# A change to a kernel

A Trainium2 kernel in Tile for eight cores. Each change is traced through the code before it is run; then its result is given, and at the end why.

## The inputs

From the reference program:

~~~python
kernel_name = 'mk_perceiver_d1_seqx_r2_0fbcc1'
~~~

The reference program's inputs, by name, type and shape, before any split over the cores:

~~~text
x: bfloat16 [1, 256, 512]
ctx_1024: bfloat16 [1, 25088, 512]
L0_xattn_Wk: bfloat16 [512, 512]
L0_xattn_Wv: bfloat16 [512, 512]
L0_xattn_bv: bfloat16 [512]
L0_xattn_Wq: bfloat16 [512, 512]
L0_xattn_bq: bfloat16 [512]
L0_xattn_Wo: bfloat16 [512, 512]
L0_xattn_bo: bfloat16 [512]
L0_attn_W1: bfloat16 [512, 512]
L0_attn_W2: bfloat16 [512, 512]
L0_attn_bias: bfloat16 [512]
L0_attn_embeddings_table: bfloat16 [21, 512]
L0_ffn_router_w: bfloat16 [8, 512]
L0_ffn_expert_bias: bfloat16 [8]
L0_ffn_w1: bfloat16 [8, 1024, 512]
L0_ffn_w3: bfloat16 [8, 1024, 512]
L0_ffn_w2: bfloat16 [8, 512, 1024]
L0_ffn_sw1: bfloat16 [2, 1024, 512]
L0_ffn_sw3: bfloat16 [2, 1024, 512]
L0_ffn_sw2: bfloat16 [2, 512, 1024]
~~~

## The kernel

This version passes the check below. Parts that the changes do not touch are left out, as marked.

~~~python
import numpy as np
from concourse import mybir
import concourse.bass as bass
from concourse.masks import make_identity
BF = mybir.dt.bfloat16
F = mybir.dt.float32
U = mybir.dt.uint32
I32 = mybir.dt.int32
AF = mybir.ActivationFunctionType
ALU = mybir.AluOpType
AX = mybir.AxisListType
ENG = mybir.EngineType
G8 = [list(range(8))]
EIGHT = ("core_a", "core_b", "hbm")
EPS = 1e-5
KEYS = 3136
SCALE = 512.0 ** -0.5
OP, STAGE = 0, 1
W = 36
def input_shard_spec():
    return {
        "ctx_1024": (None, EIGHT, None),
        "L0_xattn_Wo": (EIGHT, None),
        "L0_xattn_bo": (EIGHT,),
        "L0_ffn_w1": (None, EIGHT, None),
        "L0_ffn_w3": (None, EIGHT, None),
        "L0_ffn_w2": (None, None, EIGHT),
        "L0_ffn_sw1": (None, EIGHT, None),
        "L0_ffn_sw3": (None, EIGHT, None),
        "L0_ffn_sw2": (None, None, EIGHT),
    }
def _tables():
    t = np.zeros((8, 128, W + 256), np.float32)
    for r in range(8):
        t[r, :, 0:W] = (16 * r - 20 + np.arange(W) >= 0)[None, :]
        for f in range(64):
            d = 64 * r + f
            h, j, two = d // 256, (d % 256) // 2, d % 2
            t[r, j, W + (2 * h + two) * 64 + f] = 1.0
    return t
def kernel(tc, ins, outs):
    nc = tc.nc
    x = ins["x"]
    ctx = ins["ctx_1024"]
    out = outs[0]
    tab = nc.inline_tensor(_tables(), name="rank_tables")
    V, A, T, P_ = nc.vector, nc.scalar, nc.tensor, nc.gpsimd
    SY = mybir.DependencyInfo(mybir.DependencyClass.Sync, mybir.DependencyReason.DATA)
    def after(dma, on):
        tc.add_manual_dep(dma.ins, on.ins.name, SY, reason="keep the DMA queues short for an exchange")
    with (
        tc.sbuf_pool(name="c", bufs=1) as cp,
        tc.psum_pool(name="s", bufs=5) as ps,
        tc.psum_pool(name="o", bufs=2) as po,
        tc.psum_pool(name="m", bufs=1) as pm,
        tc.manual_schedule(),
    ):
        def sb(shape, dt, name, bufs=1):
            return cp.tile(shape, dt, name=name, bufs=bufs)
        def st():
            return ps.tile([128, 512], F, name="s")
        def mt():
            return pm.tile([128, 512], F, name="m")
        def bcopy(dst, src):
            V.tensor_scalar(dst.bitcast(U), src.bitcast(U), 0, None, op0=ALU.bitwise_or)
        def acopy(dst, src):
            A.copy(dst.bitcast(BF), src.bitcast(BF))
        def hcopy(dst, src):
            bcopy(dst[:, 0:256], src[:, 0:256])
            acopy(dst[:, 256:512], src[:, 256:512])
        wqs = ins["L0_xattn_Wq"][:, :].rearrange("(c p) d -> p c d", p=128)
        wq = [sb([128, 4, 256], BF, f"wq{h}") for h in range(2)]
        A.dma_start(out=wq[0][:], in_=wqs[:, :, 0:256])
        A.dma_start(out=wq[1][:, 0:2, :], in_=wqs[:, 0:2, 256:512])
        brow = sb([2, 512], BF, "brow")
        A.dma_start(out=brow[0:1, :], in_=ins["L0_xattn_bq"][:].unsqueeze(0))
        A.dma_start(out=wq[1][:, 2:4, :], in_=wqs[:, 2:4, 256:512])
        A.dma_start(out=brow[1:2, :], in_=ins["L0_xattn_bv"][:].unsqueeze(0))
        busy = sb([128, 512], BF, "busy")
        V.memset(busy[:], 1.0)
        warmup = [po.tile([128, 512], F, name="o")[:]]
        def keep_clock(n):
            for _ in range(n):
                T.matmul(warmup[0], lhsT=busy[:, 0:128], rhs=busy[:], start=True, stop=True)
        keep_clock(6)
        idb = sb([128, 128], BF, "idb")
        make_identity(nc, idb[:])
        idf = sb([128, 128], F, "idf")
        make_identity(nc, idf[:])
        mean_w = sb([128, 128], BF, "mean_w")
        V.memset(mean_w[:], 1.0 / 512.0)
        ones = sb([128, 128], F, "ones")
        V.memset(ones[:], 1.0)
        onesb = sb([128, 128], BF, "onesb")
        V.memset(onesb[:], 1.0)
        mhalf = sb([32, 1], F, "mhalf")
        V.memset(mhalf[:], -0.5)
        ebz = sb([128, 8], BF, "ebz")
        V.memset(ebz[:], 0.0)
        ct = sb([128, 512], BF, "ctxt")
        V.memset(ct[:], 0.0)
        bvb = sb([128, 4, 128], BF, "bvb")
        V.memset(bvb[:], 0.0)
        wo = sb([128, 512], BF, "wo")
        V.memset(wo[:], 0.0)
        bo = sb([128, 64], BF, "bo")
        V.memset(bo[:], 0.0)
        pr = sb([128, 2, 3328], BF, "pr")
        V.memset(pr[:, :, KEYS:], 0.0)
        warm = sb([1, 8], F, "warm")
        V.memset(warm[:], 1.0)
        A.activation(warm[:, 0:1], warm[:, 1:2], AF.Exp)
        iot = sb([128, 8], F, "iot")
        for e in range(8):
            P_.memset(iot[:, e : e + 1], float(e))
        pid = nc.sync.partition_id()
        xo = sb([32, 512], BF, "xo")
        nc.sync.dma_start(out=xo[:], in_=x[0, bass.ds(pid * 32, 32), :])
        cs = []
        def load_ctx(t):
            c = sb([128, 1024], BF, f"ctx{t}")
            cs.append(c)
            return nc.sync.dma_start(
                out=c[:], in_=ctx[0, 256 * t : 256 * t + 256, :].rearrange("(p two) d -> p (two d)", two=2)
            )
        load_ctx(0)
        wk = sb([128, 4, 512], BF, "wk")
        nc.sync.dma_start(out=wk[:], in_=ins["L0_xattn_Wk"][:, :].rearrange("(c p) d -> p c d", p=128))
        nc.sync.dma_start(out=ct[0:64, :], in_=ctx[0, 3072:3136, :])
        for t in range(1, 3):
            load_ctx(t)
        nc.sync.dma_start(out=wo[0:64, :], in_=ins["L0_xattn_Wo"][:, :])
        c3 = sb([128, 1024], BF, "ctx3")
        cs.append(c3)
        src3 = ctx[0, 768:1024, :].rearrange("(p two) d -> p two d", two=2)
        def load_half(two):
            return nc.sync.dma_start(out=c3[:, 512 * two : 512 * two + 512], in_=src3[:, two, :])
        load_half(0)
        cT, cP = {}, {}
        def ctx_transpose(t, halves=(0, 1)):
            if 0 in halves:
                if t % 2 == 0:
                    cT[t // 2] = sb([128, 2, 512], F, "k4", 8)
                cP[t] = st()
            dst = cT[t // 2][:, t % 2, :]
            pt = cP[t]
            for two in halves:
                for h in range(2):
                    o = (2 * h + two) * 128
                    T.transpose(
                        pt[:, o : o + 128], cs[t][:, two * 512 + 256 * h : two * 512 + 256 * h + 256].bitcast(F), idf[:]
                    )
            if 1 in halves:
                (bcopy if t % 2 else acopy)(dst, pt[:])
        stt = sb([32, 6], F, "stt")
        mv = sb([32, 2], F, "mv")
        V.bn_stats(stt[:], xo[:])
        V.bn_aggr(mv[:], stt[:])
        rs0 = sb([32, 1], F, "rs0")
        ve0 = sb([32, 1], F, "ve0")
        V.tensor_scalar(ve0[:], mv[:, 1:2], EPS, None, op0=ALU.add)
        P_.tensor_tensor(rs0[:], ve0[:], mhalf[:], op=ALU.pow)
        xn = sb([32, 512], BF, "xn")
        wqT = sb([128, 2, 512], F, "wqT")
        def wq_transpose(h, eng):
            pt = st()
            for c in range(4):
                T.transpose(pt[:, c * 128 : c * 128 + 128], wq[h][:, c, :].bitcast(F), idf[:])
            eng(wqT[:, h, :], pt[:])
        wq_transpose(0, acopy)
        pt = st()
        ptb = pt[:].bitcast(BF)
        for c in range(4):
            T.transpose(ptb[:, c * 2 : c * 2 + 2], brow[:, c * 128 : c * 128 + 128], idb[0:2, 0:2])
        bcol = sb([128, 4, 2], F, "bcol")
        A.copy(bcol[:], ptb[:, 0:8].rearrange("p (c k) -> p c k", k=2))
        V.tensor_scalar(xn[:], xo[:], mv[:, 0:1], rs0[:, 0:1], op0=ALU.subtract, op1=ALU.mult)
        wq_transpose(1, bcopy)
        wqTb = wqT[:].bitcast(BF).rearrange("p h (e two) -> p h e two", two=2)
        pt = st()
        ptb = pt[:].bitcast(BF)
        for ci in range(4):
            h, two = ci // 2, ci % 2
            T.transpose(ptb[:, ci * 32 : ci * 32 + 32], xn[:, 256 * h + two : 256 * h + 256 : 2], idb[0:32, 0:32])
        xnT = sb([128, 4, 32], BF, "xnT")
        A.copy(xnT[:], ptb[:, 0:128].rearrange("p (c t) -> p c t", c=4))
        ctx_transpose(0)
        pq = mt()
        for m in range(4):
            for ci in range(4):
                h, two = ci // 2, ci % 2
                T.matmul(
                    pq[:, m * 32 : m * 32 + 32],
                    lhsT=wqTb[:, h, m * 128 : m * 128 + 128, two],
                    rhs=xnT[:, ci, :],
                    start=(ci == 0),
                    stop=(ci == 3),
                )
        qpT = sb([128, 4, 32], BF, "qpT")
        V.tensor_tensor(
            qpT[:],
            pq[:, 0:128].rearrange("p (m t) -> p m t", m=4),
            bcol[:, 0:4, 0:1].to_broadcast([128, 4, 32]),
            op=ALU.add,
        )
        V.tensor_copy(bvb[:, :, 0], bcol[:, :, 1])
        keep_clock(1)
        pq2 = mt()
        for ci in range(4):
            h, two = ci // 2, ci % 2
            for m in range(4):
                T.matmul(
                    pq2[:, ci * 32 : ci * 32 + 32],
                    lhsT=wk[:, m, 256 * h + two : 256 * h + 256 : 2],
                    rhs=qpT[:, m, :],
                    start=(m == 0),
                    stop=(m == 3),
                )
        qk_own = sb([128, 32, 4], BF, "qk_own")
        qk_ready = V.tensor_scalar(
            qk_own[:].rearrange("p t c -> p c t"), pq2[:, 0:128].rearrange("p (c t) -> p c t", c=4), SCALE, None, op0=ALU.mult
        )
        ctT = sb([128, 2, 128], F, "ctT")
        pt = st()
        for h in range(2):
            T.transpose(pt[:, 128 * h : 128 * h + 128], ct[:, 256 * h : 256 * h + 256].bitcast(F), idf[:])
        acopy(ctT[:].rearrange("j h k -> j (h k)"), pt[:, 0:256])
        qk = sb([128, 8, 32, 4], BF, "qk")
        with tc.collective(replica_groups=G8, shared_outs=[qk[:]], sems=1) as cc:
            (r,) = cc.sems
            inc = cc.remote_dma_broadcast_einops(
                qk[:].rearrange("p r t c -> p r (t c)"), qk_own[:].rearrange("p t c -> p (t c)"), remote_sem=r,
                repeat="R p f -> S p R f",
            )
            cc.wait_inc(r, inc, acquire=[qk[:]])
        qkv = qk[:].rearrange("p r t c -> p (r t) c")
        after(load_half(1), qk_ready)
        for t in range(4, 12):
            load_ctx(t)
        xw = []
        for g in range(2):
            w = sb([W, 512], BF, f"xw{g}")
            if g == 0:
                nc.sync.dma_start(out=w[0:4, :], in_=x[0, bass.ds(((pid * 4 + 59) % 64) * 4, 4), :])
                nc.sync.dma_start(out=w[4:20, :], in_=x[0, bass.ds(((pid + 15) % 16) * 16, 16), :])
                nc.sync.dma_start(out=w[20:36, :], in_=x[0, bass.ds(pid * 16, 16), :])
            else:
                nc.sync.dma_start(out=w[:], in_=x[0, bass.ds(pid * 16 + 108, W), :])
            xw.append(w)
        ew = sb([30, 512], BF, "ew")
        nc.sync.dma_start(out=ew[0:21, :], in_=ins["L0_attn_embeddings_table"][:, :])
        nc.sync.dma_start(out=ew[21:22, :], in_=ins["L0_attn_bias"][:].unsqueeze(0))
        nc.sync.dma_start(out=ew[22:30, :], in_=ins["L0_ffn_router_w"][:, :])
        rt = sb([128, W + 256], F, "rt")
        nc.sync.dma_start(out=rt[:], in_=tab[bass.ds(pid, 1), :, :].rearrange("o p f -> p (o f)"))
        wv = sb([128, 4, 512], BF, "wv")
        nc.sync.dma_start(out=wv[:], in_=ins["L0_xattn_Wv"][:, :].rearrange("(c p) d -> p c d", p=128))
        nc.sync.dma_start(out=bo[0:1, :], in_=ins["L0_xattn_bo"][:].unsqueeze(0))
        nc.sync.dma_start(out=ebz[0:1, :], in_=ins["L0_ffn_expert_bias"][:].unsqueeze(0))
        UO = [4, 0, 1, 2, 3]
        w13n, w2n = {}, {}
        def load_moe(u):
            w = sb([128, 2, 2, 512], BF, f"w13_{u}")
            first = None
            for k, (nm_, snm) in enumerate((("L0_ffn_w1", "L0_ffn_sw1"), ("L0_ffn_w3", "L0_ffn_sw3"))):
                src = ins[snm][0:2, :, :] if u == 4 else ins[nm_][2 * u : 2 * u + 2, :, :]
                d = nc.sync.dma_start(out=w[:, k], in_=src.rearrange("e p d -> p e d"))
                first = first or d
            w13n[u] = w
            w = sb([128, 4, 2, 128], BF, f"w2_{u}")
            src = ins["L0_ffn_sw2"][0:2, :, :] if u == 4 else ins["L0_ffn_w2"][2 * u : 2 * u + 2, :, :]
            for e in range(2):
                nc.sync.dma_start(out=w[:, :, e, :], in_=src[e].rearrange("(p i) k -> p i k", i=4))
            w2n[u] = w
            return first
        load_moe(4)
        load_moe(0)
        wa = []
        def rows_transpose():
            pt = mt()
            ptb = pt[:].bitcast(BF)
            for ci in range(4):
                h, two = ci // 2, ci % 2
                T.transpose(ptb[:, ci * 32 : ci * 32 + 30], ew[:, 256 * h + two : 256 * h + 256 : 2], idb[0:30, 0:30])
            A.copy(ewT[:], ptb[:, 0:128].rearrange("p (c k) -> p c k", c=4)[:, :, 0:30])
        ewT = sb([128, 4, 30], BF, "ewT")
        rwT = ewT[:, :, 22:30]
# ... lines 288 to 290 left out
        ls = sb([128, 2, 8], F, "ls")
        def softmax_part(b, i, s_ap, k0, n, mid=None):
            if i == 0:
                V.tensor_reduce(nm[:, b, 0:1], s_ap, axis=AX.X, op=ALU.max, negate=True)
            else:
                V.tensor_reduce(cm[:, b, i : i + 1], s_ap, axis=AX.X, op=ALU.max, negate=True)
                V.tensor_tensor(nm[:, b, i : i + 1], nm[:, b, i - 1 : i], cm[:, b, i : i + 1], op=ALU.min)
            if mid:
                mid()
            A.activation(
                pr[:, b, k0 : k0 + n], s_ap, AF.Exp, bias=nm[:, b, i : i + 1], accum_out=ls[:, b, i : i + 1]
            )
        def scores(b, i, before=None, mid=None):
            s = st()
            for t in range(2):
                v = cT[i][:, t, :].bitcast(BF).rearrange("j (h two p d) -> j h p two d", h=2, two=2, d=2)
                for ci in range(4):
                    T.matmul(
                        s[:, t * 256 : t * 256 + 256].rearrange("q (p two) -> q p two", two=2),
                        lhsT=qkv[:, 128 * b : 128 * b + 128, ci],
                        rhs=v[:, ci // 2, :, :, ci % 2],
                        start=(ci == 0),
                        stop=(ci == 3),
                    )
            if before:
                before()
            softmax_part(b, i + 1, s[:], 512 * i, 512, mid)
        fs = sb([128, 2, 8], F, "fs")
        fl = sb([128, 2, 8], F, "fl")
        stat = [sb([128, 2], F, f"stat{b}") for b in range(2)]
        def factors(b):
            A.activation(fs[:, b, 0:7], nm[:, b, 0:7], AF.Exp, bias=nm[:, b, 6:7], scale=-1.0)
        def stats(b):
            V.tensor_copy(stat[b][:, 0:1], nm[:, b, 6:7])
            return V.scalar_tensor_tensor(
                fl[:, b, 0:7], fs[:, b, 0:7], 1.0, ls[:, b, 0:7], op0=ALU.mult, op1=ALU.mult,
                accum_out=stat[b][:, 1:2],
            )
        def rescale(b, eng, chunks=(1, 2, 3, 4, 5, 0)):
            for i in chunks:
                k0, n = (3072, 64) if i == 0 else (512 * (i - 1), 512)
                eng.tensor_scalar(pr[:, b, k0 : k0 + n], pr[:, b, k0 : k0 + n], fs[:, b, i : i + 1], None, op0=ALU.mult)
        ctx_transpose(1)
        ctx_transpose(2)
        pt = mt()
        ptb = pt[:].bitcast(BF)
        for m in range(4):
            T.transpose(ptb[:, m * 128 : m * 128 + 128], wo[:, m * 128 : m * 128 + 128], idb[:])
        woT = sb([128, 4, 64], BF, "woT")
        V.tensor_copy(woT[:], ptb[:, 0:512].rearrange("p (m o) -> p m o", m=4)[:, :, 0:64])
        ctx_transpose(3, (0,))
        s = st()
        v = ctT[:].bitcast(BF).rearrange("j h (k d) -> j h k d", d=2)
        for b in range(2):
            for ci in range(4):
                T.matmul(
                    s[:, b * 64 : b * 64 + 64],
                    lhsT=qkv[:, 128 * b : 128 * b + 128, ci],
                    rhs=v[:, ci // 2, 0:64, ci % 2],
                    start=(ci == 0),
                    stop=(ci == 3),
                )
        for b in range(2):
            softmax_part(b, 0, s[:, b * 64 : b * 64 + 64], 3072, 64)
        for i in range(5):
            scores(0, i, lambda: ctx_transpose(2 * i + 3, (0, 1) if i else (1,)), (lambda: ctx_transpose(2 * i + 4)) if i < 4 else rows_transpose)
        scores(0, 5, mid=lambda: factors(0))
        gbc = [None, None]
        gws = [None, None]
        def stats_exchange(b):
            alls = sb([128, 9, 2], F, f"alls{b}")
            with tc.collective(replica_groups=G8, shared_outs=[alls[:, 0:8]], sems=1) as cc:
                (r,) = cc.sems
                inc = cc.remote_dma_broadcast_einops(alls[:, 0:8], stat[b][:], remote_sem=r, repeat="R p f -> S p R f")
                cc.wait_inc(r, inc, acquire=[alls[:, 0:8]])
            return alls
        def stats_max(b, alls):
            gm = sb([128, 1], F, f"gm{b}")
            ge = sb([128, 9], F, f"ge{b}")
            V.tensor_copy(alls[:, 8, :], stat[b][:])
            V.tensor_reduce(gm[:], alls[:, 0:8, 0], axis=AX.X, op=ALU.min)
            A.activation(ge[:], alls[:, :, 0], AF.Exp, bias=gm[:], scale=-1.0)
            return ge
        def stats_global(b, alls, ge):
            gl = sb([128, 8], F, f"gl{b}")
            lt = sb([128, 1], F, f"lt{b}")
            gw = sb([128, 128], F, f"gw{b}")
            V.scalar_tensor_tensor(
                gl[:], ge[:, 0:8], 1.0, alls[:, 0:8, 1], op0=ALU.mult, op1=ALU.mult, accum_out=lt[:]
            )
            yield OP
            V.reciprocal(lt[:], lt[:])
            yield OP
# ... lines 384 to 386 left out
        def stats_spread(b):
            pg = mt()
            T.matmul(pg[:, 0:128], lhsT=gws[b][:], rhs=idf[:], start=True, stop=True)
            g = sb([128, 128], F, f"gbc{b}")
            V.tensor_copy(g[:], pg[:, 0:128])
            gbc[b] = g
# ... lines 393 to 395 left out
        def window_transpose():
            pt = st()
            ptb = pt[:].bitcast(BF).rearrange("p (g f) -> p g f", g=2)
            for g in range(2):
                for ci in range(4):
                    h, two = ci // 2, ci % 2
                    T.transpose(ptb[:, g, ci * W : ci * W + W], xw[g][:, 256 * h + two : 256 * h + 256 : 2], idb[0:W, 0:W])
            src = [ptb[:, g, 0 : 4 * W].rearrange("p (c t) -> p c t", c=4) for g in range(2)]
            yield
            A.copy(xwT[1][:], src[1])
            V.tensor_tensor(xwT[0][:], src[0], rt[:, 0:W].unsqueeze(1).to_broadcast([128, 4, W]), op=ALU.mult)
            yield
        OT = []
        for g in range(2):
            OT.append(sb([128, 148, 4], BF, f"OT{g}"))
        P_.memset(OT[0][:, 0:20, :], 0.0)
        prf = pr[:].bitcast(F)
        pTs, oo, ob = [{}, {}], [], []
        def p_transpose_part(b, g, eng):
            if g == 0:
                if b == 0:
                    o = po.tile([128, 512], F, name="o")
                    oo.append([o[:, 128 * c : 128 * c + 128] for c in range(4)])
                else:
                    o = [po.tile([128, 512], F, name="o") for _ in range(2)]
                    oo.append([o[c // 2][:, 128 * (c % 2) : 128 * (c % 2) + 128] for c in range(4)])
                ob.append(o)
            pt = st()
            if g == 3:
                pT = sb([128, 1, 128], BF, "pT3", 2)
                pTs[b][g] = pT[:].unsqueeze(3)
                T.transpose(pt[:, 0:64].bitcast(BF), pr[:, b, 3072:3200], idb[:])
                eng(pT[:].bitcast(F).rearrange("p t q -> p (t q)"), pt[:, 0:64])
                return
            pT = sb([128, 4, 128], F, f"pT{g}", 2)
            pTs[b][g] = (pT[:].bitcast(BF).rearrange("p t (q two) -> p t q two", two=2))
            for k in range(4):
                t = 4 * g + k
                T.transpose(pt[:, k * 128 : k * 128 + 128], prf[:, b, 128 * t : 128 * t + 128], idf[:])
            eng(pT[:].rearrange("p t q -> p (t q)"), pt[:])
        KG = [range(0, 4), range(4, 8), range(8, 12), range(12, 13)]
        def o_group(b, g, cs_=range(4)):
            for c in cs_:
                for t in KG[g]:
                    for two in range(2 if t < 12 else 1):
                        src = cs[t] if t < 12 else ct
                        T.matmul(
                            oo[b][c],
                            lhsT=src[:, two * 512 + 128 * c : two * 512 + 128 * c + 128],
                            rhs=pTs[b][g][:, t - KG[g][0], :, two],
                            start=(g == 0 and c in ((0,), (0, 2))[b] and t == 0 and two == 0), stop=(g == (3, 1)[b]),
                            skip_group_check=True,
                        )
        def o_evac(b, h=0):
            n = 2 if b else 4
            src = ob[1][h][:, 0:256] if b else ob[0][:]
            V.tensor_tensor(
                OT[b][:, 20:148, 2 * h : 2 * h + n].rearrange("p t c -> p c t"),
                src.rearrange("p (c t) -> p c t", c=n),
                gbc[b].unsqueeze(1).to_broadcast([128, n, 128]),
                op=ALU.mult,
            )
        w13T, w2T = {}, {}
        copier = [acopy]
        def fillers():
            for i, u in enumerate(UO):
                dst = sb([128, 2, 512], F, "k4", 8)
                for k in range(2):
                    pt = st()
                    for h in range(2):
                        for e in range(2):
                            o = (2 * h + e) * 128
                            T.transpose(pt[:, o : o + 128], w13n[u][:, k, e, 256 * h : 256 * h + 256].bitcast(F), idf[:])
                    copier[0](dst[:, k, :], pt[:])
                    if k == 1:
                        w13T[u] = dst[:].bitcast(BF).rearrange(
# ... lines 472 to 474 left out
                if i % 2 == 0:
                    w2t = sb([128, 2, 512], F, "k4", 8)
                pt = st()
                for k in range(4):
                    T.transpose(
                        pt[:, k * 128 : k * 128 + 128], w2n[u][:, k].rearrange("p e k -> p (e k)").bitcast(F), idf[:]
                    )
                copier[0](w2t[:, i % 2, :], pt[:])
                w2T[u] = w2t[:, i % 2, :].bitcast(BF).rearrange("k (d s) -> k d s", s=2)
                yield
        fill = fillers()
        def FA(n=1):
            copier[0] = acopy
            for _ in range(n):
                next(fill, None)
        pending = []
        def FD(n=1):
            copier[0] = lambda dst, src: pending.append((dst, src))
            for _ in range(n):
                next(fill, None)
        def flush(n=4):
            while pending and n:
                acopy(*pending.pop(0))
                n -= 1
        def FV(n=1):
            copier[0] = bcopy
            for _ in range(n):
                next(fill, None)
        rescale(0, V, (1, 2))
        stats(0)
        alls0 = stats_exchange(0)
        scores(1, 0)
        def first_group():
            p_transpose_part(0, 0, bcopy)
            rescale(0, V, (3, 4))
        scores(1, 1, first_group)
        rescale(0, P_, (5, 0))
        pw = mt()
        for c in range(4):
            for m in range(4):
# ... lines 515 to 518 left out
        for m in range(4):
            T.matmul(pw[:, 256:320], lhsT=bvb[:, m, :], rhs=woT[:, m, :], start=(m == 0), stop=False)
        T.matmul(pw[:, 256:320], lhsT=idb[:], rhs=bo[:], start=False, stop=True)
        vo_own = sb([128, 5, 64], BF, "vo_own")
        vo_ready = A.copy(vo_own[:], pw[:, 0:320].rearrange("p (c o) -> p c o", c=5))
        for nm_ in ("L0_attn_W1", "L0_attn_W2"):
            w = sb([128, 4, 512], BF, nm_)
            for h in range(2):
                d = nc.sync.dma_start(
                    out=w[:, 2 * h : 2 * h + 2, :],
                    in_=ins[nm_][256 * h : 256 * h + 256, :].rearrange("(j two) o -> j two o", two=2),
                )
                if not wa and h == 0:
                    after(d, vo_ready)
            wa.append(w)
        vo = sb([128, 5, 8, 64], BF, "vo")
        with tc.collective(replica_groups=G8, shared_outs=[vo[:]], sems=1) as cc:
            (r,) = cc.sems
            inc = cc.remote_dma_broadcast_einops(vo[:], vo_own[:], remote_sem=r, repeat="R p c o -> S p c R o")
            cc.wait_inc(r, inc, acquire=[vo[:]])
        vov = vo[:].rearrange("p c r o -> p c (r o)")
        P_.tensor_copy(rtb[:], rt[:])
        for k in range(20):
            P_.tensor_copy(etR[:, :, k : k + 1], ewT[:, :, 20 - k : 21 - k])
        window = window_transpose()
        next(window)
        o_group(0, 0, (0, 1))
        p_transpose_part(0, 1, bcopy)
        next(window)
        o_group(0, 0, (2, 3))
        p_transpose_part(0, 2, acopy)
        o_group(0, 1, (0, 1))
        p_transpose_part(0, 3, bcopy)
        o_group(0, 1, (2, 3))
        for _ in stats_global(0, alls0, stats_max(0, alls0)):
# ... lines 554 to 559 left out
        def squares(xa, n, tag):
            sq = sb([128, 4, 2, n], BF, f"sq{tag}")
            V.tensor_copy(sq[:, :, 0, :], xa)
            V.tensor_tensor(sq[:, :, 1, :], xa, xa, op=ALU.mult)
            return sq
        def moments(sq, n, pst):
            for ci in range(4):
                T.matmul(
                    pst[:, 0 : 2 * n], lhsT=mean_w[:], rhs=sq[:, ci].rearrange("p k t -> p (k t)"),
                    start=(ci == 0), stop=(ci == 3),
                )
            return pst
        def moment(sq, k, n, pst):
            for ci in range(4):
                T.matmul(
                    pst[:, k * n : k * n + n], lhsT=mean_w[:], rhs=sq[:, ci, k, :], start=(ci == 0), stop=(ci == 3)
                )
        def normalize(xa, sq, n, xnout, tag, pst):
            late = tag[1] == "1"
            if not late:
                moments(sq, n, pst)
            else:
                moment(sq, 0, n, pst)
            mm = sb([128, n], F, f"mm{tag}")
# ... lines 584 to 589 left out
            if late:
                pst = po.tile([128, 512], F, name="o")
                moment(sq, 1, n, pst)
            V.tensor_tensor(va[:], pst[:, n : 2 * n], va[:], op=ALU.subtract)
            (P_ if late else V).tensor_tensor(
                xc[:], xa, mm[:].unsqueeze(1).to_broadcast([128, 4, n]), op=ALU.subtract
            )
            yield OP
            V.tensor_scalar(va[:], va[:], 0.0, EPS, op0=ALU.max, op1=ALU.add)
            yield OP
            v = va[:]
# ... lines 601 to 603 left out
            z = sb([128, n], F, f"rs{tag}")
            V.tensor_scalar(y[:].bitcast(I32), v.bitcast(I32), -0.5, float(0x5F3759DF), op0=ALU.mult, op1=ALU.add)
            if late:
                xcy = sb([128, 4, n], F, f"xcy{tag}")
                P_.tensor_tensor(xcy[:], xc[:], y[:].unsqueeze(1).to_broadcast([128, 4, n]), op=ALU.mult)
            yield OP
            V.tensor_tensor(a[:], y[:], y[:], op=ALU.mult)
            yield OP
            if late:
                kk = 0.375 ** 0.5
                V.scalar_tensor_tensor(a[:], a[:], kk, v, op0=ALU.mult, op1=ALU.mult)
                yield OP
                V.scalar_tensor_tensor(q[:], a[:], -10.0 / 3.0 * kk, a[:], op0=ALU.add, op1=ALU.mult)
                yield OP
                V.scalar_tensor_tensor(
                    xnout, q[:].unsqueeze(1).to_broadcast([128, 4, n]), 1.875, xcy[:], op0=ALU.add, op1=ALU.mult
                )
                yield OP
                return
            V.tensor_tensor(a[:], a[:], v, op=ALU.mult)
            yield OP
            V.scalar_tensor_tensor(q[:], a[:], -10.0 / 3.0, a[:], op0=ALU.add, op1=ALU.mult)
            yield OP
            V.scalar_tensor_tensor(z[:], q[:], 5.0, y[:], op0=ALU.add, op1=ALU.mult)
            yield OP
            V.scalar_tensor_tensor(
                xnout, xc[:], 0.375, z[:].unsqueeze(1).to_broadcast([128, 4, n]), op0=ALU.mult, op1=ALU.mult
            )
            yield OP
        def run(g):
            while next(g, STAGE) != STAGE:
                pass
        def both(*gs):
            gs = list(gs)
            while gs:
                gs = [g for g in gs if next(g, STAGE) != STAGE]
        xgs = [None, None]
        def chain(g):
            Os = sb([128, W, 4], BF, f"Os{g}")
            otv = OT[g][:].rearrange("p t c -> p (t c)")
            win = bass.AP(otv.tensor, otv.offset, [list(otv.ap[0]), [64, 8], [1, 4 * W]])
            with tc.collective(replica_groups=G8, shared_outs=[Os[:]], shared_ins=[OT[g][:]], sems=1) as cc:
                (r,) = cc.sems
                inc = cc.remote_dma_broadcast_einops(
                    Os[:].rearrange("p t c -> p (t c)"), win, remote_sem=r, reduce="R p S f -> S p f", op=ALU.add
                )
                cc.wait_inc(r, inc, acquire=[Os[:]], acquire_for_writing=[OT[g][:]])
            yield STAGE
            mask = rtb[:, 0:W] if g == 0 else onesb[:, 0:W]
            px = st()
            for mi in range(4):
                h, two = mi // 2, mi % 2
# ... lines 656 to 660 left out
                T.matmul(
                    px[:, mi * W : mi * W + W], lhsT=vov[:, 4, 256 * h + two : 256 * h + 256 : 2], rhs=mask,
                    start=False, stop=True,
                )
            x1 = sb([128, 4, W], F, f"x1{g}")
# ... lines 666 to 685 left out
            def proj(w, wt, src):
                for mi in range(4):
                    h, two = mi // 2, mi % 2
                    for ci in range(4):
                        T.matmul(
                            p2[:, mi * 16 : mi * 16 + 16],
                            lhsT=wt[:, ci, 256 * h + two : 256 * h + 256 : 2],
                            rhs=src[:, ci, :],
                            start=(w == 0 and mi == 0 and ci == 0),
                            stop=(w == 1 and ci == 3),
                            skip_group_check=True,
                        )
# ... lines 698 to 709 left out
            with tc.collective(replica_groups=G8, shared_outs=[xg[:]], sems=1) as cc:
# ... lines 711 to 714 left out
                )
                cc.wait_inc(r, inc, acquire=[xg[:]])
            yield STAGE
        ys = [None, None]
# ... lines 719 to 753 left out
        def act_split(g, u, gts, sgs, cb, hh):
            for s2 in range(2):
                sc = sb([128, 128], BF, "scs", 2)
                V.tensor_tensor(sc[:], sgs[s2][:], cb[:, u, :], op=ALU.mult)
                yield OP
                V.tensor_tensor(hh[:, s2, :], gts[s2][:, 128:256], sc[:], op=ALU.mult)
                yield OP
# ... lines 761 to 774 left out
        def hidden():
            return sb([128, 2, 128], BF, "hh", 6)
        def down(g, u, hh, only=None):
            order = [(s2, n) for s2 in range(2) for n in range(2) if only in (None, s2)]
            if g == 1 and u == 3:
                order.sort(key=lambda sn: sn[1])
            for s2, n in order:
                    T.matmul(
                        ys[g][n], lhsT=hh[:, s2, :], rhs=w2T[u][:, ycut[g] * n : (512 if n else ycut[g]), s2],
                        start=(u == 4 and s2 == 0 and (n == 0 or g == 1)), stop=(u == 3 and s2 == 1),
                        skip_group_check=True,
                    )
        def finish_half(g, res):
# ... lines 788 to 793 left out
            if g == 0:
                ysum = sb([128, 64], BF, f"ysum{g}")
                with tc.collective(replica_groups=G8, shared_outs=[ysum[:]], shared_ins=[yb[:]], sems=1) as cc:
                    (r,) = cc.sems
                    inc = cc.remote_dma_broadcast_einops(
                        ysum[:], yb[:], remote_sem=r, reduce="R p (S f) -> S p f", op=ALU.add, sizes={"S": 8}
                    )
                    cc.wait_inc(r, inc, acquire=[ysum[:]], acquire_for_writing=[yb[:]])
                yield STAGE
                V.tensor_tensor(yo[:], ysum[:], res[:], op=ALU.add)
            else:
                ysl = sb([128, 8, 64], BF, "ysl")
                with tc.collective(replica_groups=G8, shared_outs=[ysl[:]], sems=1) as cc:
# ... lines 807 to 809 left out
                    )
                    cc.wait_inc(r, inc, acquire=[ysl[:]])
                warmup[0] = st()[:, 0:512]
                keep_clock(6)
# ... lines 814 to 817 left out
            with tc.collective(replica_groups=G8, shared_outs=[fin[:]], sems=1) as cc:
                (r,) = cc.sems
                inc = cc.remote_dma_broadcast_einops(fin[:], yo[:], remote_sem=r, repeat="R p f -> S p R f")
                cc.wait_inc(r, inc, acquire=[fin[:]])
            nc.sync.dma_start(out=out[0, 128 * g : 128 * g + 128, :], in_=fin[:].rearrange("p r f -> p (r f)"))
            yield STAGE
        class Moe:
            def __init__(self, g):
                self.g = g
                self.gate, self.h = {}, {}
            def router(self):
                g = self.g
                self.xv = xgs[g][:, 0].rearrange("p r t c -> p (r t) c")
                self.pl = mt()
                for ci in range(4):
                    T.matmul(self.pl[:, 0:8], lhsT=self.xv[:, :, ci], rhs=rwT[:, ci, :], start=(ci == 0), stop=False)
                T.matmul(self.pl[:, 0:8], lhsT=onesb[:], rhs=ebz[:], start=False, stop=True)
# ... lines 835 to 864 left out
            def spread(self):
                g = self.g
                pc = mt()
                for u in range(4):
                    T.matmul(
                        pc[:, u * 128 : u * 128 + 128],
                        lhsT=self.cwl[:, 2 * u : 2 * u + 2, :].rearrange("p e k -> p (e k)"), rhs=idb[:],
                        start=True, stop=True,
                    )
                self.cb = sb([128, 4, 128], BF, f"cb{g}")
                A.copy(self.cb[:], pc[:].rearrange("p (u t) -> p u t", u=4))
            def accumulator(self):
                g = self.g
                ya = po.tile([128, 512], F, name="o")
                ys[g] = [ya[:, 0:384], st()[:, 0:128]] if g else [ya[:, 0:256], ya[:, 256:512]]
            def up(self, u):
                self.gate[u] = up(self.g, u)
            def up_split(self, u):
                self.gate[u] = up_split(self.g, u)
            def act(self, u):
                self.h[u] = hidden()
                for _ in act(self.g, u, *self.gate[u], None if u == 4 else self.cb, self.h[u]):
                    pass
            def act_split(self, u):
                self.h[u] = hidden()
                for _ in act_split(self.g, u, *self.gate[u], self.cb, self.h[u]):
                    pass
            def down(self, u, only=None):
                down(self.g, u, self.h[u], only)
            def residual(self):
# ... lines 895 to 906 left out
            def finish(self):
                return finish_half(self.g, self.res)
        def step(g, n):
            for _ in range(n):
                next(g)
# ... lines 912 to 917 left out
        scores(1, 5, mid=lambda: factors(1))
# ... lines 919 to 1024 left out
~~~

## The check

Each version is built for the chip and then run in the instruction-level simulator with its race detector on. The run must end, and the outputs must be finite and agree with the reference within bounds. A version can fail by a data race, a semaphore race, a deadlock, NaN or inf, wrong values, a read of memory that it has not written, or a refusal by the build. The simulator fills memory that was never written with NaN and refuses most reads of bytes that still belong to an earlier tile. Tile gives a tile its slot at its first write; tiles of one tag take their slots in the order in which the code first writes them, while other ready work may be reordered; a deadlock over slots is found when the kernel is built. The race detector takes semaphore waits and drains, with what follows from them, as order. Queue order serves between TensorE's matmuls and transposes, except in the row-tile case below; on another engine it does not order a compute instruction's write after an earlier compute instruction's read, whatever the distance. It also counts as data races, when nothing orders them, two engines on one PSUM bank and 32-partition quadrant, reads included; two matmuls from different row tiles of one tiling mode into one bank and quadrant; and two Pool instructions in which different Q7 cores both read or both write the same 16 partitions, the cores being counted from each operand's start partition. A wait on an engine's compute instruction covers its earlier compute instructions. Most reads of SBUF or PSUM bytes last written under another tensor's name are refused, padding included.

## Change 1, to the kernel above

~~~diff
--- before.py
+++ after.py
@@ -20,6 +20,9 @@
 def input_shard_spec():
     return {
         "ctx_1024": (None, EIGHT, None),
+        "L0_xattn_Wq": (EIGHT, None),
+        "L0_xattn_Wk": (EIGHT, None),
+        "L0_xattn_bq": (EIGHT,),
         "L0_xattn_Wo": (EIGHT, None),
         "L0_xattn_bo": (EIGHT,),
         "L0_ffn_w1": (None, EIGHT, None),
@@ -68,13 +71,16 @@
         def hcopy(dst, src):
             bcopy(dst[:, 0:256], src[:, 0:256])
             acopy(dst[:, 256:512], src[:, 256:512])
-        wqs = ins["L0_xattn_Wq"][:, :].rearrange("(c p) d -> p c d", p=128)
-        wq = [sb([128, 4, 256], BF, f"wq{h}") for h in range(2)]
-        A.dma_start(out=wq[0][:], in_=wqs[:, :, 0:256])
-        A.dma_start(out=wq[1][:, 0:2, :], in_=wqs[:, 0:2, 256:512])
+        xf = sb([128, 2, 512], BF, "xf")
+        for a in range(2):
+            A.dma_start(out=xf[:, a, :], in_=x[0, 128 * a : 128 * a + 128, :])
+        wq = sb([64, 512], BF, "wq")
+        A.dma_start(out=wq[:], in_=ins["L0_xattn_Wq"][:, :])
+        wk = sb([64, 512], BF, "wk")
+        A.dma_start(out=wk[:], in_=ins["L0_xattn_Wk"][:, :])
         brow = sb([2, 512], BF, "brow")
-        A.dma_start(out=brow[0:1, :], in_=ins["L0_xattn_bq"][:].unsqueeze(0))
-        A.dma_start(out=wq[1][:, 2:4, :], in_=wqs[:, 2:4, 256:512])
+        V.memset(brow[:], 0.0)
+        A.dma_start(out=brow[0:1, 0:64], in_=ins["L0_xattn_bq"][:].unsqueeze(0))
         A.dma_start(out=brow[1:2, :], in_=ins["L0_xattn_bv"][:].unsqueeze(0))
         busy = sb([128, 512], BF, "busy")
         V.memset(busy[:], 1.0)
@@ -93,7 +99,7 @@
         V.memset(ones[:], 1.0)
         onesb = sb([128, 128], BF, "onesb")
         V.memset(onesb[:], 1.0)
-        mhalf = sb([32, 1], F, "mhalf")
+        mhalf = sb([128, 1], F, "mhalf")
         V.memset(mhalf[:], -0.5)
         ebz = sb([128, 8], BF, "ebz")
         V.memset(ebz[:], 0.0)
@@ -113,9 +119,6 @@
         iot = sb([128, 8], F, "iot")
         for e in range(8):
             P_.memset(iot[:, e : e + 1], float(e))
-        pid = nc.sync.partition_id()
-        xo = sb([32, 512], BF, "xo")
-        nc.sync.dma_start(out=xo[:], in_=x[0, bass.ds(pid * 32, 32), :])
         cs = []
         def load_ctx(t):
             c = sb([128, 1024], BF, f"ctx{t}")
@@ -124,18 +127,12 @@
                 out=c[:], in_=ctx[0, 256 * t : 256 * t + 256, :].rearrange("(p two) d -> p (two d)", two=2)
             )
         load_ctx(0)
-        wk = sb([128, 4, 512], BF, "wk")
-        nc.sync.dma_start(out=wk[:], in_=ins["L0_xattn_Wk"][:, :].rearrange("(c p) d -> p c d", p=128))
         nc.sync.dma_start(out=ct[0:64, :], in_=ctx[0, 3072:3136, :])
         for t in range(1, 3):
             load_ctx(t)
         nc.sync.dma_start(out=wo[0:64, :], in_=ins["L0_xattn_Wo"][:, :])
-        c3 = sb([128, 1024], BF, "ctx3")
-        cs.append(c3)
-        src3 = ctx[0, 768:1024, :].rearrange("(p two) d -> p two d", two=2)
-        def load_half(two):
-            return nc.sync.dma_start(out=c3[:, 512 * two : 512 * two + 512], in_=src3[:, two, :])
-        load_half(0)
+        for t in range(3, 6):
+            load_ctx(t)
         cT, cP = {}, {}
         def ctx_transpose(t, halves=(0, 1)):
             if 0 in halves:
@@ -152,74 +149,73 @@
                     )
             if 1 in halves:
                 (bcopy if t % 2 else acopy)(dst, pt[:])
-        stt = sb([32, 6], F, "stt")
-        mv = sb([32, 2], F, "mv")
-        V.bn_stats(stt[:], xo[:])
-        V.bn_aggr(mv[:], stt[:])
-        rs0 = sb([32, 1], F, "rs0")
-        ve0 = sb([32, 1], F, "ve0")
-        V.tensor_scalar(ve0[:], mv[:, 1:2], EPS, None, op0=ALU.add)
-        P_.tensor_tensor(rs0[:], ve0[:], mhalf[:], op=ALU.pow)
-        xn = sb([32, 512], BF, "xn")
-        wqT = sb([128, 2, 512], F, "wqT")
-        def wq_transpose(h, eng):
+        stt = sb([128, 2, 6], F, "stt")
+        mv = sb([128, 2, 2], F, "mv")
+        rs0 = sb([128, 2], F, "rs0")
+        ve0 = sb([128, 2], F, "ve0")
+        xn = sb([128, 2, 512], BF, "xn")
+        for a in range(2):
+            V.bn_stats(stt[:, a, :], xf[:, a, :])
+            V.bn_aggr(mv[:, a, :], stt[:, a, :])
+            V.tensor_scalar(ve0[:, a : a + 1], mv[:, a, 1:2], EPS, None, op0=ALU.add)
+            P_.tensor_tensor(rs0[:, a : a + 1], ve0[:, a : a + 1], mhalf[:], op=ALU.pow)
+        for a in range(2):
+            V.tensor_scalar(
+                xn[:, a, :], xf[:, a, :], mv[:, a, 0:1], rs0[:, a : a + 1], op0=ALU.subtract, op1=ALU.mult
+            )
+        pt = mt()
+        ptb = pt[:].bitcast(BF)
+        for ci in range(4):
+            h, two = ci // 2, ci % 2
+            T.transpose(ptb[:, ci * 64 : ci * 64 + 64], wq[:, 256 * h + two : 256 * h + 256 : 2], idb[0:64, 0:64])
+        wqT = sb([128, 4, 64], BF, "wqT")
+        A.copy(wqT[:].rearrange("p c m -> p (c m)"), ptb[:, 0:256])
+        ctx_transpose(0)
+        xnT = sb([128, 4, 2, 128], BF, "xnT")
+        for a in range(2):
             pt = st()
-            for c in range(4):
-                T.transpose(pt[:, c * 128 : c * 128 + 128], wq[h][:, c, :].bitcast(F), idf[:])
-            eng(wqT[:, h, :], pt[:])
-        wq_transpose(0, acopy)
-        pt = st()
+            ptb = pt[:].bitcast(BF)
+            for ci in range(4):
+                h, two = ci // 2, ci % 2
+                T.transpose(ptb[:, ci * 128 : ci * 128 + 128], xn[:, a, 256 * h + two : 256 * h + 256 : 2], idb[:])
+            (A.copy if a == 0 else V.tensor_copy)(xnT[:, :, a, :], ptb[:, 0:512].rearrange("p (c t) -> p c t", c=4))
+        pt = mt()
         ptb = pt[:].bitcast(BF)
         for c in range(4):
             T.transpose(ptb[:, c * 2 : c * 2 + 2], brow[:, c * 128 : c * 128 + 128], idb[0:2, 0:2])
         bcol = sb([128, 4, 2], F, "bcol")
         A.copy(bcol[:], ptb[:, 0:8].rearrange("p (c k) -> p c k", k=2))
-        V.tensor_scalar(xn[:], xo[:], mv[:, 0:1], rs0[:, 0:1], op0=ALU.subtract, op1=ALU.mult)
-        wq_transpose(1, bcopy)
-        wqTb = wqT[:].bitcast(BF).rearrange("p h (e two) -> p h e two", two=2)
-        pt = st()
-        ptb = pt[:].bitcast(BF)
+        pq = mt()
+        for ci in range(4):
+            T.matmul(
+                pq[0:64, 0:256], lhsT=wqT[:, ci, :], rhs=xnT[:, ci].rearrange("p a t -> p (a t)"),
+                start=(ci == 0), stop=(ci == 3),
+            )
+        qpT = sb([64, 256], BF, "qpT")
+        V.tensor_scalar(qpT[:], pq[0:64, 0:256], bcol[0:64, 0, 0:1], SCALE, op0=ALU.add, op1=ALU.mult)
+        ctx_transpose(1, (0,))
+        part = sb([128, 256, 4], BF, "part")
+        pk = [st(), st()]
         for ci in range(4):
             h, two = ci // 2, ci % 2
-            T.transpose(ptb[:, ci * 32 : ci * 32 + 32], xn[:, 256 * h + two : 256 * h + 256 : 2], idb[0:32, 0:32])
-        xnT = sb([128, 4, 32], BF, "xnT")
-        A.copy(xnT[:], ptb[:, 0:128].rearrange("p (c t) -> p c t", c=4))
-        ctx_transpose(0)
-        pq = mt()
-        for m in range(4):
-            for ci in range(4):
-                h, two = ci // 2, ci % 2
-                T.matmul(
-                    pq[:, m * 32 : m * 32 + 32],
-                    lhsT=wqTb[:, h, m * 128 : m * 128 + 128, two],
-                    rhs=xnT[:, ci, :],
-                    start=(ci == 0),
-                    stop=(ci == 3),
-                )
-        qpT = sb([128, 4, 32], BF, "qpT")
-        V.tensor_tensor(
-            qpT[:],
-            pq[:, 0:128].rearrange("p (m t) -> p m t", m=4),
-            bcol[:, 0:4, 0:1].to_broadcast([128, 4, 32]),
-            op=ALU.add,
+            T.matmul(
+                pk[h][:, two * 256 : two * 256 + 256], lhsT=wk[:, 256 * h + two : 256 * h + 256 : 2], rhs=qpT[:],
+                start=True, stop=True,
+            )
+        ctx_transpose(1, (1,))
+        V.tensor_copy(bvb[:, :, 0], bcol[:, :, 1])
+        A.copy(part[:, :, 0:2].rearrange("p t c -> p c t"), pk[0][:].rearrange("p (c t) -> p c t", c=2))
+        part_ready = V.tensor_copy(
+            part[:, :, 2:4].rearrange("p t c -> p c t"), pk[1][:].rearrange("p (c t) -> p c t", c=2)
         )
-        V.tensor_copy(bvb[:, :, 0], bcol[:, :, 1])
-        keep_clock(1)
-        pq2 = mt()
-        for ci in range(4):
-            h, two = ci // 2, ci % 2
-            for m in range(4):
-                T.matmul(
-                    pq2[:, ci * 32 : ci * 32 + 32],
-                    lhsT=wk[:, m, 256 * h + two : 256 * h + 256 : 2],
-                    rhs=qpT[:, m, :],
-                    start=(m == 0),
-                    stop=(m == 3),
-                )
-        qk_own = sb([128, 32, 4], BF, "qk_own")
-        qk_ready = V.tensor_scalar(
-            qk_own[:].rearrange("p t c -> p c t"), pq2[:, 0:128].rearrange("p (c t) -> p c t", c=4), SCALE, None, op0=ALU.mult
-        )
+        qk_own = sb([128, 128], BF, "qk_own")
+        with tc.collective(replica_groups=G8, shared_outs=[qk_own[:]], shared_ins=[part[:]], sems=1) as cc:
+            (r,) = cc.sems
+            inc = cc.remote_dma_broadcast_einops(
+                qk_own[:], part[:].rearrange("p t c -> p (t c)"), remote_sem=r, reduce="R p (S f) -> S p f", op=ALU.add,
+                sizes={"S": 8},
+            )
+            cc.wait_inc(r, inc, acquire=[qk_own[:]], acquire_for_writing=[part[:]])
         ctT = sb([128, 2, 128], F, "ctT")
         pt = st()
         for h in range(2):
@@ -229,14 +225,15 @@
         with tc.collective(replica_groups=G8, shared_outs=[qk[:]], sems=1) as cc:
             (r,) = cc.sems
             inc = cc.remote_dma_broadcast_einops(
-                qk[:].rearrange("p r t c -> p r (t c)"), qk_own[:].rearrange("p t c -> p (t c)"), remote_sem=r,
+                qk[:].rearrange("p r t c -> p r (t c)"), qk_own[:], remote_sem=r,
                 repeat="R p f -> S p R f",
             )
             cc.wait_inc(r, inc, acquire=[qk[:]])
         qkv = qk[:].rearrange("p r t c -> p (r t) c")
-        after(load_half(1), qk_ready)
-        for t in range(4, 12):
+        after(load_ctx(6), part_ready)
+        for t in range(7, 12):
             load_ctx(t)
+        pid = nc.sync.partition_id()
         xw = []
         for g in range(2):
             w = sb([W, 512], BF, f"xw{g}")
@@ -330,7 +327,6 @@
             for i in chunks:
                 k0, n = (3072, 64) if i == 0 else (512 * (i - 1), 512)
                 eng.tensor_scalar(pr[:, b, k0 : k0 + n], pr[:, b, k0 : k0 + n], fs[:, b, i : i + 1], None, op0=ALU.mult)
-        ctx_transpose(1)
         ctx_transpose(2)
         pt = mt()
         ptb = pt[:].bitcast(BF)
@@ -338,7 +334,9 @@
             T.transpose(ptb[:, m * 128 : m * 128 + 128], wo[:, m * 128 : m * 128 + 128], idb[:])
         woT = sb([128, 4, 64], BF, "woT")
         V.tensor_copy(woT[:], ptb[:, 0:512].rearrange("p (m o) -> p m o", m=4)[:, :, 0:64])
-        ctx_transpose(3, (0,))
+        ctx_transpose(3)
+        ctx_transpose(4)
+        ctx_transpose(5)
         s = st()
         v = ctT[:].bitcast(BF).rearrange("j h (k d) -> j h k d", d=2)
         for b in range(2):
@@ -353,7 +351,11 @@
         for b in range(2):
             softmax_part(b, 0, s[:, b * 64 : b * 64 + 64], 3072, 64)
         for i in range(5):
-            scores(0, i, lambda: ctx_transpose(2 * i + 3, (0, 1) if i else (1,)), (lambda: ctx_transpose(2 * i + 4)) if i < 4 else rows_transpose)
+            bt, mt_ = ([None, 7, 9, 11, None][i], [6, 8, 10, None, -1][i])
+            scores(
+                0, i, (lambda: ctx_transpose(bt)) if bt else None,
+                rows_transpose if mt_ == -1 else (lambda: ctx_transpose(mt_)) if mt_ else None,
+            )
         scores(0, 5, mid=lambda: factors(0))
         gbc = [None, None]
         gws = [None, None]
~~~

### Trace

1. Hunks, in order.
 - Shard spec: `L0_xattn_Wq`, `L0_xattn_Wk` become [64, 512] per core and `L0_xattn_bq` becomes [64].
 - Loads: new `xf` [128, 2, 512]; `wq` and `wk` [64, 512]; `brow` gets a memset and a 64-wide bq row.
 - `mhalf` grows to 128 rows. `pid`, `xo`, the old `wk` load and the `c3`/`load_half` pair go; `load_ctx(3..5)` come in.
 - Projection: layer norm of all 256 tokens, `wqT`, `xnT`, `bcol`, `pq`, `qpT`, `pk` (two "s" tiles), `part`, and a new reducing collective into `qk_own` [128, 128].
 - Gather: source is `qk_own[:]`; `after(load_ctx(6), part_ready)`; `pid` moves down.
 - Score order: `ctx_transpose(1)` moves up; 3, 4, 5 run before the scores; the callbacks in the loop change.

2. Do the shards give the right projection? The old code loads Wq rows as e = c*128+p and contracts over columns d, so rows are outputs. A row shard holds 64 outputs. `wqT[p, ci, m]` is Wq[m, 256h+two+2p], from `wq[:, 256 * h + two : 256 * h + 256 : 2]`: 128 columns, 64 partitions, identity `idb[0:64, 0:64]`, out [128, 64]. `xnT[p, ci, a, t]` uses the same column stride. So `pq[0:64, 0:256]` is Wq_shard times xn for token 128a+t, over ci 0..3 with start at 0 and stop at 3. The channel sets agree.

3. Is the bias right? `V.memset(brow[:], 0.0)` precedes both DMAs, so columns 64..511 of row 0 are zero, not NaN. After the [2,128] transposes, `bcol[p, 0, 0]` for p<64 is bq[p], and `bcol[0:64, 0, 0:1]` is the per-partition scalar. `bcol[:, :, 1]` is bv for all 512, and `bvb` takes it as before. SCALE multiplies (q+bq), equal by linearity to the old scaling after Wk. Operands: one PSUM tensor and an fp32 pointer scalar, legal for VectorE.

4. Does the sum over cores equal the old product? Old: `wk[:, m, ...]` against `qpT[:, m, :]`, summed over all 512 e. New: each core contracts its 64 e into `pk[h][:, two*256 : +256]`, for 256 tokens. The same spec on Wq, Wk and bq keeps e aligned on each core. `start=True` on the second half of each bank clears the bits but not the data, as the Trainium skill's PSUM page states, and nothing accumulates here. The first half survives.

5. Layout of the reduction. `part[:, :, 0:2]` takes pk[0] as c=0,1 and `part[:, :, 2:4]` takes pk[1] as c=2,3, which is ci = 2h+two. Flattened, (t c) is 1024 columns; `sizes={"S": 8}` gives f=128, that is 32 tokens of 4. Core 0 gets tokens 0..31, core 3 gets 96..127, core 7 gets 224..255, the same tokens that `pid * 32` selected. The gather writes `qk[:, r]` from 128 columns: [r, 32, 4]. `qkv` is unchanged. The printed `ysum` exchange has the same einops form, with bf16 ADD, so the form and dtype have a working instance. Eight bf16-rounded partials add a relative error of about bf16 size to the logits; whether the bounds feel this depends on the check, but the same rounding already exists in `qk_own`.

6. Is `qk_own` read too early by the second collective? `cc.wait_inc(r, inc, acquire=[qk_own[:]], acquire_for_writing=[part[:]])` makes the arrival the write that the next DMA's read depends on. `part` is listed in `shared_ins`, and both of its writers, the A.copy and the V.tensor_copy, come before the block. Nothing writes `part` afterwards. `qk` is written only by the gather. The two collectives take separate `sems=1` semaphores, so one's increments do not meet the other's wait.

7. PSUM slots of tag "s" (5). First writes: ctx0, xn a=0, xn a=1, ctx1, pk0, pk1, ctT. The sixth reuses ctx0's slot, freed by its `acopy`, which is earlier in the ACT stream. ctx1 stays open while the pk matmuls run, but pk needs `wk`, xnT's readers and `qpT`, none of which wait on the second half of ctx1. The seventh waits for the xnT a=0 copy, long issued. No cycle arises.

8. Tag "m" has one slot: wqT, brow, pq, woT, then rows. wqT is evacuated by A before the brow transposes, brow by `A.copy(bcol...)`, pq by the V op into `qpT`. ACT's order is wqT, ctx0, xnT a=0, bcol; each waits on a TensorE instruction already issued ahead. V's xnT a=1 copy precedes qpT. It closes without a loop. Tag "o" loses a `keep_clock(1)`, which only frees the slot earlier.

9. PSUM conflicts? A reads pk[0] and V reads pk[1], which are different banks. ctx1 is copied by V alone after both halves. All K=64 and K=2 operands start at partition 0, so no second row tile enters a bank.

10. Pool. The two `pow` ops have every operand starting at partition 0, so each core keeps its own 16 partitions. They write different columns of `rs0`. V reads `rs0[:, a : a + 1]` in a later loop, and Tile places the semaphore. `mhalf` is memset over all 128 rows.

11. Context order. `cs` is appended 0, then 1,2, then 3..5, then 6, then 7..11, so indices match. Could a score run before its transposes? i=0 needs 0,1, done. i=1 needs 2,3 and i=2 needs 4,5, done before `s = st()`. At i=0 mid is 6; at i=1 before is 7, mid is 8; at i=2 before is 9, mid is 10; at i=3 before is 11. So i=3 finds 6,7, i=4 finds 8,9 and i=5 finds 10,11. Even t always comes first and allocates `cT[t // 2]`. The lambdas read `bt` and `mt_` while the same iteration's `scores` runs, so late binding does no harm; `mt_` does not shadow `mt`. At i=4 `-1` selects `rows_transpose`, as before.

12. Six "k4" buffers are held by ctx, as before, within 8. `after(load_ctx(6), part_ready)`: `load_ctx` returns the DMA, and `part_ready` depends on wq, wk, xf and brow, which load on the ACT queue. No transpose before it needs ctx6. `pid` is set before its first remaining use in `xw`. `xo`, `load_half` and `qk_ready` have no remaining printed reader.

13. Space: removed per partition are 4096 (wq), 4096 (wk), 4096 (wqT), 1024 (xo); added are 2048 (xf), 1024+1024, 512, 2048 (part), with xn, xnT and qpT growing by about 3 KiB. The net is a decrease.

14. Weighing. No printed line yields a fault. The riskiest new access is the gather's read of `qk_own`, now filled by remote accumulating writes; `acquire=[qk_own[:]]` closes it. Residual doubt lies in rounding and in two adjacent collectives. The forecast is a pass.

Verdict before the run: it passes the check (chance of passing: 81 in 100).

### Result

The version passed the check.

## Why change 1 passed

A near version produced NaN or inf:

~~~text
concourse.bass_interp.WorkerFailure: Worker process crashed during simulation: 1 (exit code 1), 2 (exit code 1), 3 (exit code 1), 4 (exit code 1), 5 (exit code 1), 6 (exit code 1), 7 (exit code 1), 8 (exit code 1)
Worker 1 raised bass_rust.NonfiniteError: m_225 has 448 nan elements, 43.75%
(The other workers' errors are in this exception's `raised`, and on stderr.)
~~~

From that version to this one:

~~~diff
--- before.py
+++ after.py
@@ -80,4 +80,5 @@
         A.dma_start(out=wk[:], in_=ins["L0_xattn_Wk"][:, :])
         brow = sb([2, 512], BF, "brow")
+        V.memset(brow[:], 0.0)
         A.dma_start(out=brow[0:1, 0:64], in_=ins["L0_xattn_bq"][:].unsqueeze(0))
         A.dma_start(out=brow[1:2, :], in_=ins["L0_xattn_bv"][:].unsqueeze(0))
~~~

The easiest place to break is `brow`. In the kernel before the change both rows are filled whole, because bq and bv each load 512 values. With bq sharded, `A.dma_start(out=brow[0:1, 0:64], ...)` writes only 64 of row 0's 512 columns, while the four transposes `brow[:, c * 128 : c * 128 + 128]` still read all of them. `V.memset(brow[:], 0.0)`, issued before both DMAs, supplies the rest; Tile orders the overlapping writes.

The near version lacks just that line. Its message, "448 nan elements, 43.75%", fits: 512 - 64 = 448, and 448 / 1024 is 43.75% of a [2, 512] tile. `m_225` is not `brow` itself: `m` is the name that `mt()` gives its PSUM tiles. The four transposes move `brow` into `ptb[:, 0:8]` of one such tile, again 128 * 8 = 1024 elements, which `A.copy(bcol[:], ...)` reads, so the 448 unwritten values of `brow` show up there. The deciding rule is the check's: never-written memory holds NaN.

The bias actually used is `bcol[0:64, 0, 0:1]`, from the 64 loaded columns, and bv comes from row 1. Whether a chip would give wrong numbers without the memset is not run.

The rest agrees: all three shards split the same 64 outputs per core, the reduction sums eight partials of 1024 columns into 128-column slices, and each context pair is transposed before its scores.

The trace in hindsight. The forecast was right. Step 3 decided it: it named the memset and columns 64..511 of row 0, which is exactly the 448 elements.

Step 6 is false in "makes the arrival the write": with `reduce=`, `r` counts the peers' reads of this core's `part` (64), not data arriving in `qk_own`. Step 14 is false in "filled by remote accumulating writes": each receiver pulls its slice from all eight sources. How the local pull is ordered before the gather is not printed, so "closes it" there rested on a guess about the builder.

The pass settles step 5's rounding doubt and step 14's doubt about two adjacent collectives, for this check.

To carry over. When a load is narrowed by sharding but a later instruction still reads the full tile, check that some earlier write covers the columns the load no longer fills.
